# A change to a kernel

A Trainium2 kernel in Tile for eight cores. Each change is traced through the code before it is run; then its result is given, and at the end why.

## The inputs

From the reference program:

~~~python
kernel_name = 'mk_cond_resid_d2_seqx_r4_3ade89'
~~~

The reference program's inputs, by name, type and shape, before any split over the cores:

~~~text
x: bfloat16 [128, 64, 1024]
cond_128: bfloat16 [128, 128]
fside_S_0: bfloat16 [64]
L0_cond_weight: bfloat16 [64, 16, 9]
L0_cond_c_weight: bfloat16 [64, 128]
L1_cond_W0: bfloat16 [128, 128]
L1_cond_b0: bfloat16 [128]
L1_cond_W1: bfloat16 [128, 128]
L1_cond_b1: bfloat16 [128]
L1_cond_W2: bfloat16 [128, 8]
L1_cond_b2: bfloat16 [8]
L1_cond_weight: bfloat16 [8, 64, 64, 1]
L1_cond_bias_k: bfloat16 [8, 64]
~~~

## The kernel

This version passes the check below.

~~~python
import numpy as np
from concourse import mybir, bass
from concourse.libnrt import PhysicalAddress, get_dma_mask_from_physical, logical_to_physical_core_id
BF = mybir.dt.bfloat16
F32 = mybir.dt.float32
ALU = mybir.AluOpType
ACTF = mybir.ActivationFunctionType
NP = 8
GROUPS = [(0, 1), (1, 2), (2, 4), (4, 8)]
def input_shard_spec():
    m = ("core_a", "core_b", "hbm")
    return {"x": (m, None, None), "cond_128": (m, None)}
def _phys(lg, arm):
    return logical_to_physical_core_id(lg, arm.node_id_4, trn_type="TRN2")
def _nbits(m):
    return bin(m).count("1")
def _store_order():
    items = []
    for i in range(NP):
        t = 8.0 + 2.9 * i
        items.append((t, 0, i))
        for r in range(1, 4):
            items.append((t + 2.5, r, i))
        for r in range(4, 8):
            items.append((max(t + 3.0, 8.0 + 2.0 + 5.0 * (i + 1)), r, i))
    return [(r, i) for _, r, i in sorted(items)]
def kernel(tc, ins, outs):
    nc = tc.nc
    out = outs[0]
    x = ins["x"]
    with (
        tc.sbuf_pool(name="const", bufs=1) as cp,
        tc.sbuf_pool(name="work", bufs=3) as wp,
        tc.psum_pool(name="pprep", bufs=2) as pprep,
        tc.psum_pool(name="pconv", bufs=4) as pconv,
        tc.psum_pool(name="pout", bufs=2) as pout,
    ):
        recv = [cp.tile([128, 7, 1024], BF, name=f"recv{i}") for i in range(NP)]
        res = [cp.tile([128, 1024], BF, name=f"res{i}") for i in range(NP)]
        xg = [cp.tile([128, 2 * (b - a), 1032], BF, name=f"xg{a}") for a, b in GROUPS]
        xt = [xg[g][:, 2 * (i - a) : 2 * (i - a) + 2] for i in range(NP) for g, (a, b) in enumerate(GROUPS) if a <= i < b]
        with tc.manual_schedule():
            _compute(tc, nc, ins, x, cp, wp, pprep, pconv, pout, res, xg, xt)
        pid = nc.sync.partition_id()
        with tc.collective(replica_groups=[list(range(8))], shared_outs=[r[:] for r in recv], sems=2 * NP) as cc:
            for arm in tc.SwitchCoreId([mybir.EngineType.Pool]):
                lgc = arm.logical
                r = lgc % 8
                dst = _phys(lgc - r, arm)
                pa = PhysicalAddress.from_phys(dst)
                if r != 0:
                    mask = get_dma_mask_from_physical(arm.pa.phys, dst)
                    for i in range(NP):
                        cc.remote_dma(
                            recv[i][:, r - 1], res[i][:], remote_sem=cc.sems[2 * i + (r >= 4)], pid=pa.pnc,
                            routing_id=pa.rid, dma_engine_mask=mask,
                        )
                else:
                    cc.wait_entry_barrier(synchronizes=[q[:] for q in recv])
                    for i in range(NP):
                        for cls, rr in ((0, range(1, 4)), (1, range(4, 8))):
                            n = sum(_nbits(get_dma_mask_from_physical(_phys(lgc + q, arm), arm.pa.phys)) for q in rr)
                            cc.wait_inc(cc.sems[2 * i + cls], n, acquire=[recv[i][:, rr[0] - 1 : rr[-1]]])
        with tc.If(pid == 0):
            for r, i in _store_order():
                b = (r * NP + i) * 2
                src = res[i][:] if r == 0 else recv[i][:, r - 1]
                dst = out[b : b + 2].rearrange("b c l -> (b c) l")
                cuts = (0, 512, 1024) if r == 0 and i == 0 else (0, 1024)
                for u, v in zip(cuts, cuts[1:]):
                    nc.sync.dma_start(out=dst[:, u:v], in_=src[:, u:v])
def _compute(tc, nc, ins, x, cp, wp, pprep, pconv, pout, res, xg, xt):
    c_sb = cp.tile([16, 128], BF, name="c_sb")
    nc.sync.dma_start(out=c_sb[:], in_=ins["cond_128"][:, :])
    w0 = cp.tile([128, 128], BF, name="w0")
    nc.sync.dma_start(out=w0[:], in_=ins["L1_cond_W0"][:, :])
    rows = cp.tile([1, 392], BF, name="rows")
    b0r, b1r, b2r, fsr = rows[:, 0:128], rows[:, 128:256], rows[:, 256:264], rows[:, 264:328]
    nc.sync.dma_start(out=b0r, in_=ins["L1_cond_b0"][:].unsqueeze(0))
    w1 = cp.tile([128, 128], BF, name="w1")
    nc.sync.dma_start(out=w1[:], in_=ins["L1_cond_W1"][:, :])
    nc.sync.dma_start(out=b1r, in_=ins["L1_cond_b1"][:].unsqueeze(0))
    w2 = cp.tile([128, 8], BF, name="w2")
    nc.sync.dma_start(out=w2[:], in_=ins["L1_cond_W2"][:, :])
    nc.sync.dma_start(out=b2r, in_=ins["L1_cond_b2"][:].unsqueeze(0))
    def load_x(g):
        a, b = GROUPS[g]
        nc.sync.dma_start(out=xg[g][0:64, :, 4:1028], in_=x[2 * a : 2 * b].rearrange("b c l -> c b l"))
    load_x(0)
    warm = cp.tile([128, 128], BF, name="warm")
    nc.vector.memset(warm[:], 0.0)
    dmy = cp.tile([1, 8], F32, name="dmy")
    nc.vector.memset(dmy[:], 0.0)
    dmy2 = cp.tile([1, 8], F32, name="dmy2")
    nc.scalar.activation(dmy2[:], dmy[:], ACTF.Gelu)
    ones = cp.tile([1, 16], BF, name="ones")
    nc.vector.memset(ones[:], 1.0)
    ident = cp.tile([128, 128], BF, name="ident")
    nc.gpsimd.memset(ident[:], 0.0)
    nc.gpsimd.affine_select(
        out=ident[:], in_=ident[:], pattern=[[-1, 128]], compare_op=ALU.not_equal, fill=1.0, base=0, channel_multiplier=1
    )
    wc = cp.tile([64, 144], BF, name="wc")
    nc.gpsimd.dma_start(out=wc[:], in_=ins["L0_cond_weight"][:, :, :].rearrange("o c k -> o (c k)"))
    cw = cp.tile([64, 128], BF, name="cw")
    nc.sync.dma_start(out=cw[:], in_=ins["L0_cond_c_weight"][:, :])
    wk = cp.tile([128, 4, 64], BF, name="wk")
    nc.sync.dma_start(
        out=wk[:].rearrange("p a i -> p (a i)"),
        in_=ins["L1_cond_weight"][:, :, :, :].rearrange("k (oh ol) i u -> (k oh) (ol i u)", ol=4),
    )
    load_x(1)
    bkl = cp.tile([128, 4], BF, name="bkl")
    nc.gpsimd.dma_start(out=fsr, in_=ins["fside_S_0"][:].unsqueeze(0))
    nc.gpsimd.dma_start(out=bkl[:], in_=ins["L1_cond_bias_k"][:, :].rearrange("k (oh ol) -> (k oh) ol", ol=4))
    for g in range(2, len(GROUPS)):
        load_x(g)
    for g in range(len(GROUPS)):
        nc.vector.memset(xg[g][:, :, 0:4], 0.0)
        nc.vector.memset(xg[g][:, :, 1028:1032], 0.0)
    at = cp.tile([128, NP, 128], BF, name="at")
    nc.vector.memset(at[:], 0.0)
    gm = cp.tile([64, 4], BF, name="gm")
    m16 = cp.tile([128, 16], BF, name="m16")
    idh = cp.tile([128, 64], F32, name="idh")
    with nc.allow_low_precision("sums of zeros and a single one"):
        nc.vector.tensor_reduce(
            gm[:], ident[0:64, 0:64].rearrange("p (r c) -> p r c", r=4), axis=mybir.AxisListType.X, op=ALU.add
        )
        nc.vector.tensor_reduce(m16[:], ident[:].rearrange("p (k o) -> p o k", o=16), axis=mybir.AxisListType.X, op=ALU.add)
    nc.vector.tensor_tensor(idh[:], ident[:, 0:64], ident[:, 64:128], op=ALU.add)
    wcm = cp.tile([64, 4, 144], BF, name="wcm")
    wcv = wcm[:].rearrange("p r (c k) -> p k (r c)", k=9)
    def shift(i, eng, u=0, v=1031, ss=slice(0, 2)):
        eng.tensor_copy(xt[i][64:128, ss, u:v], xt[i][0:64, ss, u + 1 : v + 1])
    def ps(shape):
        return pprep.tile(shape, F32, tag="prep", name="prep")
    mm = nc.tensor.matmul
    wps = ps([128, 128])
    def warmup(n):
        for _ in range(n):
            mm(wps[:], lhsT=warm[:], rhs=warm[:], start=True, stop=True)
    cT_p = ps([128, 16])
    cT = cp.tile([128, 16], BF, name="cT")
    h_p = ps([128, 16])
    h1 = cp.tile([128, 16], BF, name="h1")
    h2_p = ps([128, 16])
    h2 = cp.tile([128, 16], BF, name="h2")
    lg = ps([16, 8])
    warmup(15)
    mm(cT_p[:], lhsT=c_sb[:], rhs=ident[0:16, 0:16], start=True, stop=True)
    nc.vector.tensor_copy(cT[:], cT_p[:])
    nc.vector.tensor_tensor(
        wcm[:], wc[:].unsqueeze(1).to_broadcast([64, 4, 144]), gm[:].unsqueeze(2).to_broadcast([64, 4, 144]), op=ALU.mult
    )
    warmup(3)
    mm(h_p[:], lhsT=w0[:], rhs=cT[:], start=True, stop=False)
    warmup(1)
    mm(h_p[:], lhsT=b0r, rhs=ones[:], start=False, stop=True)
    nc.scalar.activation(h1[:], h_p[:], ACTF.Gelu)
    warmup(4)
    mm(h2_p[:], lhsT=w1[:], rhs=h1[:], start=True, stop=False)
    warmup(1)
    mm(h2_p[:], lhsT=b1r, rhs=ones[:], start=False, stop=True)
    nc.scalar.activation(h2[:], h2_p[:], ACTF.Gelu)
    warmup(4)
    mm(lg[:], lhsT=h2[:], rhs=w2[:], start=True, stop=False)
    warmup(2)
    mm(lg[:], lhsT=ones[:], rhs=b2r, start=False, stop=True)
    warmup(5)
    lw_p = ps([128, 5, 64])
    for k in range(9):
        a, j = divmod(k, 2)
        o = lw_p[64 * j : 64 * j + 64, a]
        mm(o, lhsT=wcv[:, k], rhs=ident[0:64, 0:64], start=True, stop=(k != 4))
        if k == 4:
            mm(o, lhsT=ident[0:64, 0:64], rhs=ident[0:64, 0:64], start=False, stop=True)
    nm = cp.tile([16, 1], F32, name="nm")
    nc.vector.tensor_reduce(nm[:], lg[:], axis=mybir.AxisListType.X, op=ALU.max)
    d = cp.tile([16, 8], F32, name="d")
    nc.vector.tensor_scalar(d[:], lg[:], nm[:], None, op0=ALU.subtract)
    t = cp.tile([16, 8], F32, name="t")
    nc.scalar.activation(t[:], d[:], ACTF.Tanh, scale=0.5)
    lw = cp.tile([128, 5, 64], BF, name="lw")
    nc.scalar.copy(lw[:, 0:4], lw_p[:, 0:4])
    nc.scalar.copy(lw[0:64, 4], lw_p[0:64, 4])
    den = cp.tile([16, 8], F32, name="den")
    nc.vector.tensor_scalar(den[:], t[:], -1.0, 1.0, op0=ALU.mult, op1=ALU.add)
    rden = cp.tile([16, 8], F32, name="rden")
    nc.vector.reciprocal(rden[:], den[:])
    shift(0, nc.gpsimd, 0, 520, slice(1, 2))
    shift(0, nc.vector, 0, 520, slice(0, 1))
    e = cp.tile([16, 8], F32, name="e")
    se = cp.tile([16, 1], F32, name="se")
    nc.vector.scalar_tensor_tensor(e[:], t[:], 1.0, rden[:], op0=ALU.add, op1=ALU.mult, accum_out=se[:])
    rse = cp.tile([16, 1], F32, name="rse")
    nc.vector.reciprocal(rse[:], se[:])
    attr = cp.tile([16, 8, 16], BF, name="attr")
    nc.vector.tensor_scalar(attr[:], e[:].unsqueeze(2).to_broadcast([16, 8, 16]), rse[:], None, op0=ALU.mult)
    shift(0, nc.vector, 520, 1031)
    bkx = cp.tile([128, 16, 4], BF, name="bkx")
    nc.gpsimd.tensor_tensor(
        bkx[:], m16[:].unsqueeze(2).to_broadcast([128, 16, 4]), bkl[:].unsqueeze(1).to_broadcast([128, 16, 4]), op=ALU.mult
    )
    shift(1, nc.gpsimd)
    ys = [None] * NP
    def evac(eng, o, p, b):
        if eng == "a":
            nc.scalar.activation(o, p, ACTF.Identity, bias=b)
        else:
            nc.vector.tensor_scalar(o, p, b, None, op0=ALU.add)
    cpss = {}
    def conv_mm(i, u, v, taps=range(5)):
        if (i, u) not in cpss:
            cpss[i, u] = pconv.tile([128, 512], F32, name="cps")
        cps = cpss[i, u]
        for a in taps:
            kk = 128 if a < 4 else 64
            for s in range(2):
                mm(
                    cps[64 * s : 64 * s + 64, 0 : v - u], lhsT=lw[0:kk, a], rhs=xt[i][0:kk, s, u + 2 * a : v + 2 * a],
                    start=(a == 0), stop=(a == 4),
                )
    def conv_out(i, u, v, eng):
        if ys[i] is None:
            ys[i] = wp.tile([128, 1024], BF, name="y")
        evac(eng, ys[i][:, u:v], cpss[i, u][:, 0 : v - u], bias[:, i : i + 1])
    def stage2(i, u, v, eng):
        ops_ = pout.tile([128, 512], F32, name="ops")
        mm(ops_[:, 0 : v - u], lhsT=at[:, i], rhs=ys[i][:, u:v], start=True, stop=True)
        evac(eng, res[i][:, u:v], ops_[:, 0 : v - u], aggb[:, i : i + 1])
    conv_mm(0, 0, 256)
    cw_p = ps([128, 64])
    mm(cw_p[:], lhsT=cw[:], rhs=ident[0:64, 0:64], start=True, stop=True)
    cwT = cp.tile([128, 64], BF, name="cwT")
    nc.scalar.copy(cwT[:], cw_p[:])
    aT_p = ps([128, 16])
    mm(aT_p[:], lhsT=attr[:].rearrange("p k o -> p (k o)"), rhs=ident[0:16, 0:16], start=True, stop=True)
    R = cp.tile([128, 16, 16], BF, name="R")
    nc.vector.tensor_tensor(
        R[:], aT_p[:].unsqueeze(1).to_broadcast([128, 16, 16]), m16[:].unsqueeze(2).to_broadcast([128, 16, 16]), op=ALU.mult
    )
    attT = cp.tile([128, 16], BF, name="attT")
    nc.scalar.copy(attT[:], aT_p[:])
    conv_mm(0, 256, 512, (0, 1, 2))
    bi_p = ps([128, 8])
    cTs = cT[:].rearrange("p (a s) -> p s a", s=2)
    for s in range(2):
        o = bi_p[64 * s : 64 * s + 64]
        mm(o, lhsT=cwT[:], rhs=cTs[:, s], start=True, stop=False)
        mm(o, lhsT=fsr, rhs=ones[:, 0:8], start=False, stop=True)
    bias = cp.tile([128, 8], F32, name="bias")
    nc.scalar.copy(bias[:], bi_p[:])
    conv_out(0, 0, 256, "a")
    conv_mm(0, 256, 512, (3, 4))
    Rs = R[:].rearrange("p o (a s) -> p s o a", s=2)
    ag_p = ps([128, 4, 16, 8])
    for ol in range(4):
        for s in range(2):
            mm(ag_p[64 * s : 64 * s + 64, ol], lhsT=wk[:, ol], rhs=Rs[:, s], start=True, stop=True)
    ab_p = ps([128, 8])
    aTs = attT[:].rearrange("p (a s) -> p s a", s=2)
    for s in range(2):
        mm(ab_p[64 * s : 64 * s + 64], lhsT=bkx[:].rearrange("p a b -> p (a b)"), rhs=aTs[:, s], start=True, stop=True)
    aggb = cp.tile([128, 8], F32, name="aggb")
    def make_at(i):
        for s in range(2):
            q = slice(64 * s, 64 * s + 64)
            nc.vector.tensor_tensor(
                at[q, i, q].rearrange("p (h l) -> p l h", l=4), ag_p[q, :, :, i], idh[q].rearrange("p (h l) -> p l h", l=4), op=ALU.add
            )
    make_at(0)
    nc.scalar.copy(aggb[:], ab_p[:])
    conv_out(0, 256, 512, "v")
    conv_mm(0, 512, 768, (0, 1))
    stage2(0, 0, 256, "a")
    conv_mm(0, 512, 768, (2, 3, 4))
    stage2(0, 256, 512, "v")
    conv_mm(0, 768, 1024)
    conv_out(0, 512, 768, "a")
    conv_out(0, 768, 1024, "v")
    conv_mm(1, 0, 512)
    make_at(1)
    stage2(0, 512, 768, "a")
    stage2(0, 768, 1024, "v")
    conv_out(1, 0, 512, "a")
    for i in range(1, NP):
        if i + 1 < NP:
            shift(i + 1, nc.vector)
            make_at(i + 1)
        conv_mm(i, 512, 1024)
        conv_out(i, 512, 1024, "v")
        stage2(i, 0, 512, "a")
        if i + 1 < NP:
            conv_mm(i + 1, 0, 512)
            conv_out(i + 1, 0, 512, "a")
        stage2(i, 512, 1024, "v")
~~~

## The check

Each version is built for the chip and then run in the instruction-level simulator with its race detector on. The run must end, and the outputs must be finite and agree with the reference within bounds. A version can fail by a data race, a semaphore race, a deadlock, NaN or inf, wrong values, a read of memory that it has not written, or a refusal by the build. The simulator fills memory that was never written with NaN and refuses most reads of bytes that still belong to an earlier tile. Tile gives a tile its slot at its first write; tiles of one tag take their slots in the order in which the code first writes them, while other ready work may be reordered; a deadlock over slots is found when the kernel is built.

## Change 1, to the kernel above

~~~diff
--- before.py
+++ after.py
@@ -74,15 +74,15 @@
     nc.sync.dma_start(out=c_sb[:], in_=ins["cond_128"][:, :])
     w0 = cp.tile([128, 128], BF, name="w0")
     nc.sync.dma_start(out=w0[:], in_=ins["L1_cond_W0"][:, :])
-    rows = cp.tile([1, 392], BF, name="rows")
-    b0r, b1r, b2r, fsr = rows[:, 0:128], rows[:, 128:256], rows[:, 256:264], rows[:, 264:328]
-    nc.sync.dma_start(out=b0r, in_=ins["L1_cond_b0"][:].unsqueeze(0))
+    bc = cp.tile([128, 2], BF, name="bc")
+    rows = cp.tile([1, 72], BF, name="rows")
+    b2r, fsr = rows[:, 0:8], rows[:, 8:72]
+    nc.sync.dma_start(out=bc[:, 0:1], in_=ins["L1_cond_b0"][:].unsqueeze(1))
     w1 = cp.tile([128, 128], BF, name="w1")
     nc.sync.dma_start(out=w1[:], in_=ins["L1_cond_W1"][:, :])
-    nc.sync.dma_start(out=b1r, in_=ins["L1_cond_b1"][:].unsqueeze(0))
+    nc.sync.dma_start(out=bc[:, 1:2], in_=ins["L1_cond_b1"][:].unsqueeze(1))
     w2 = cp.tile([128, 8], BF, name="w2")
     nc.sync.dma_start(out=w2[:], in_=ins["L1_cond_W2"][:, :])
-    nc.sync.dma_start(out=b2r, in_=ins["L1_cond_b2"][:].unsqueeze(0))
     def load_x(g):
         a, b = GROUPS[g]
         nc.sync.dma_start(out=xg[g][0:64, :, 4:1028], in_=x[2 * a : 2 * b].rearrange("b c l -> c b l"))
@@ -95,11 +95,14 @@
     nc.scalar.activation(dmy2[:], dmy[:], ACTF.Gelu)
     ones = cp.tile([1, 16], BF, name="ones")
     nc.vector.memset(ones[:], 1.0)
+    half = cp.tile([16, 8], F32, name="half")
+    nc.vector.memset(half[:], 0.5)
     ident = cp.tile([128, 128], BF, name="ident")
     nc.gpsimd.memset(ident[:], 0.0)
     nc.gpsimd.affine_select(
         out=ident[:], in_=ident[:], pattern=[[-1, 128]], compare_op=ALU.not_equal, fill=1.0, base=0, channel_multiplier=1
     )
+    nc.gpsimd.dma_start(out=b2r, in_=ins["L1_cond_b2"][:].unsqueeze(0))
     wc = cp.tile([64, 144], BF, name="wc")
     nc.gpsimd.dma_start(out=wc[:], in_=ins["L0_cond_weight"][:, :, :].rearrange("o c k -> o (c k)"))
     cw = cp.tile([64, 128], BF, name="cw")
@@ -147,27 +150,24 @@
     h2_p = ps([128, 16])
     h2 = cp.tile([128, 16], BF, name="h2")
     lg = ps([16, 8])
+    def make_wcm(eng, r):
+        n = r.stop - r.start
+        eng.tensor_tensor(
+            wcm[:, r], wc[:].unsqueeze(1).to_broadcast([64, n, 144]), gm[:, r].unsqueeze(2).to_broadcast([64, n, 144]), op=ALU.mult
+        )
     warmup(15)
     mm(cT_p[:], lhsT=c_sb[:], rhs=ident[0:16, 0:16], start=True, stop=True)
     nc.vector.tensor_copy(cT[:], cT_p[:])
-    nc.vector.tensor_tensor(
-        wcm[:], wc[:].unsqueeze(1).to_broadcast([64, 4, 144]), gm[:].unsqueeze(2).to_broadcast([64, 4, 144]), op=ALU.mult
-    )
-    warmup(3)
-    mm(h_p[:], lhsT=w0[:], rhs=cT[:], start=True, stop=False)
-    warmup(1)
-    mm(h_p[:], lhsT=b0r, rhs=ones[:], start=False, stop=True)
-    nc.scalar.activation(h1[:], h_p[:], ACTF.Gelu)
     warmup(4)
-    mm(h2_p[:], lhsT=w1[:], rhs=h1[:], start=True, stop=False)
-    warmup(1)
-    mm(h2_p[:], lhsT=b1r, rhs=ones[:], start=False, stop=True)
-    nc.scalar.activation(h2[:], h2_p[:], ACTF.Gelu)
-    warmup(4)
+    mm(h_p[:], lhsT=w0[:], rhs=cT[:], start=True, stop=True)
+    nc.scalar.activation(h1[:], h_p[:], ACTF.Gelu, bias=bc[:, 0:1])
+    warmup(6)
+    mm(h2_p[:], lhsT=w1[:], rhs=h1[:], start=True, stop=True)
+    nc.scalar.activation(h2[:], h2_p[:], ACTF.Gelu, bias=bc[:, 1:2])
+    warmup(5)
     mm(lg[:], lhsT=h2[:], rhs=w2[:], start=True, stop=False)
-    warmup(2)
     mm(lg[:], lhsT=ones[:], rhs=b2r, start=False, stop=True)
-    warmup(5)
+    warmup(9)
     lw_p = ps([128, 5, 64])
     for k in range(9):
         a, j = divmod(k, 2)
@@ -176,27 +176,28 @@
         if k == 4:
             mm(o, lhsT=ident[0:64, 0:64], rhs=ident[0:64, 0:64], start=False, stop=True)
     nm = cp.tile([16, 1], F32, name="nm")
-    nc.vector.tensor_reduce(nm[:], lg[:], axis=mybir.AxisListType.X, op=ALU.max)
     d = cp.tile([16, 8], F32, name="d")
-    nc.vector.tensor_scalar(d[:], lg[:], nm[:], None, op0=ALU.subtract)
+    nc.vector.tensor_tensor_reduce(d[:], lg[:], half[:], 1.0, -3.0e38, op0=ALU.mult, op1=ALU.max, accum_out=nm[:])
     t = cp.tile([16, 8], F32, name="t")
-    nc.scalar.activation(t[:], d[:], ACTF.Tanh, scale=0.5)
+    nc.scalar.activation(t[:], lg[:], ACTF.Tanh, bias=nm[:], scale=-0.5)
+    make_wcm(nc.gpsimd, slice(2, 4))
+    make_wcm(nc.vector, slice(0, 2))
     lw = cp.tile([128, 5, 64], BF, name="lw")
     nc.scalar.copy(lw[:, 0:4], lw_p[:, 0:4])
     nc.scalar.copy(lw[0:64, 4], lw_p[0:64, 4])
     den = cp.tile([16, 8], F32, name="den")
-    nc.vector.tensor_scalar(den[:], t[:], -1.0, 1.0, op0=ALU.mult, op1=ALU.add)
+    nc.vector.tensor_scalar(den[:], t[:], 1.0, None, op0=ALU.add)
     rden = cp.tile([16, 8], F32, name="rden")
     nc.vector.reciprocal(rden[:], den[:])
     shift(0, nc.gpsimd, 0, 520, slice(1, 2))
     shift(0, nc.vector, 0, 520, slice(0, 1))
-    e = cp.tile([16, 8], F32, name="e")
+    num = cp.tile([16, 8], F32, name="num")
     se = cp.tile([16, 1], F32, name="se")
-    nc.vector.scalar_tensor_tensor(e[:], t[:], 1.0, rden[:], op0=ALU.add, op1=ALU.mult, accum_out=se[:])
+    nc.vector.scalar_tensor_tensor(num[:], t[:], 1.0, rden[:], op0=ALU.subtract, op1=ALU.mult, accum_out=se[:])
     rse = cp.tile([16, 1], F32, name="rse")
     nc.vector.reciprocal(rse[:], se[:])
     attr = cp.tile([16, 8, 16], BF, name="attr")
-    nc.vector.tensor_scalar(attr[:], e[:].unsqueeze(2).to_broadcast([16, 8, 16]), rse[:], None, op0=ALU.mult)
+    nc.vector.tensor_scalar(attr[:], num[:].unsqueeze(2).to_broadcast([16, 8, 16]), rse[:], None, op0=ALU.mult)
     shift(0, nc.vector, 520, 1031)
     bkx = cp.tile([128, 16, 4], BF, name="bkx")
     nc.gpsimd.tensor_tensor(
@@ -229,20 +230,18 @@
         ops_ = pout.tile([128, 512], F32, name="ops")
         mm(ops_[:, 0 : v - u], lhsT=at[:, i], rhs=ys[i][:, u:v], start=True, stop=True)
         evac(eng, res[i][:, u:v], ops_[:, 0 : v - u], aggb[:, i : i + 1])
-    conv_mm(0, 0, 256)
     cw_p = ps([128, 64])
     mm(cw_p[:], lhsT=cw[:], rhs=ident[0:64, 0:64], start=True, stop=True)
     cwT = cp.tile([128, 64], BF, name="cwT")
     nc.scalar.copy(cwT[:], cw_p[:])
+    warmup(8)
+    conv_mm(0, 0, 256, (0, 1, 2))
     aT_p = ps([128, 16])
     mm(aT_p[:], lhsT=attr[:].rearrange("p k o -> p (k o)"), rhs=ident[0:16, 0:16], start=True, stop=True)
     R = cp.tile([128, 16, 16], BF, name="R")
     nc.vector.tensor_tensor(
         R[:], aT_p[:].unsqueeze(1).to_broadcast([128, 16, 16]), m16[:].unsqueeze(2).to_broadcast([128, 16, 16]), op=ALU.mult
     )
-    attT = cp.tile([128, 16], BF, name="attT")
-    nc.scalar.copy(attT[:], aT_p[:])
-    conv_mm(0, 256, 512, (0, 1, 2))
     bi_p = ps([128, 8])
     cTs = cT[:].rearrange("p (a s) -> p s a", s=2)
     for s in range(2):
@@ -251,8 +250,11 @@
         mm(o, lhsT=fsr, rhs=ones[:, 0:8], start=False, stop=True)
     bias = cp.tile([128, 8], F32, name="bias")
     nc.scalar.copy(bias[:], bi_p[:])
+    conv_mm(0, 0, 256, (3, 4))
+    attT = cp.tile([128, 16], BF, name="attT")
+    nc.scalar.copy(attT[:], aT_p[:])
+    conv_mm(0, 256, 512)
     conv_out(0, 0, 256, "a")
-    conv_mm(0, 256, 512, (3, 4))
     Rs = R[:].rearrange("p o (a s) -> p s o a", s=2)
     ag_p = ps([128, 4, 16, 8])
     for ol in range(4):
@@ -271,7 +273,7 @@
             )
     make_at(0)
     nc.scalar.copy(aggb[:], ab_p[:])
-    conv_out(0, 256, 512, "v")
+    conv_out(0, 256, 512, "a")
     conv_mm(0, 512, 768, (0, 1))
     stage2(0, 0, 256, "a")
     conv_mm(0, 512, 768, (2, 3, 4))
~~~

### Trace

1. Hunks in order.
 - Hunk 1: `rows` shrinks to [1, 72]; a new `bc` [128, 2] takes `b0` and `b1` as columns; the `b2r` load leaves the sync queue.
 - Hunk 2: adds `half` [16, 8] F32, memset to 0.5; loads `b2r` on gpsimd.
 - Hunk 3: adds the helper `make_wcm`; drops the full-size write of `wcm`; the two bias matmuls become activation biases; warmup counts change.
 - Hunk 4: replaces the max and subtract by `tensor_tensor_reduce` with `half`; tanh takes `bias=nm[:]`, `scale=-0.5`; two `make_wcm` calls appear after the tanh; `den` and `num` change sign forms.
 - Hunk 5: moves `conv_mm(0, 0, 256)` and splits it; adds `warmup(8)` after `cw_p`; moves `attT` later.
 - Hunk 6: `conv_mm(0, 0, 256, (3, 4))`, `attT` and a full `conv_mm(0, 256, 512)` now follow `bias`.
 - Hunk 7: the second evacuation changes from "v" to "a".

2. Hunk 1, operands. `bc[:, 0:1]` is written by a DMA from `b0` with shape [128, 1], and `bc[:, 1:2]` likewise from `b1`. Both come before the Gelu activations. A ScalarE bias may be a [128, 1] per-partition pointer. `h_p` has 128 partitions of hidden units, since `lhsT=w0` puts the 128 columns of `w0` on the output partitions. The old term `b0r` as lhsT [1, 128] with `ones` [1, 16] also added b0 per output partition. The values agree.

3. Hunk 1, slices of `rows`. `b2r` is 0:8 and `fsr` is 8:72, which is 64 wide, as 264:328 was. `fsr` is still loaded by gpsimd. `b2r` is loaded by gpsimd before the `lg` matmul in the code. No remaining line names `b0r` or `b1r`.

4. Hunk 4, arithmetic. `nm` = max over the row of 0.5·lg, because the product with `half` is reduced by max from -3.0e38. The tanh gives t' = tanh(max/2 − lg/2), the negative of the old t. Then `den` = t' + 1 equals the old 1 − t. `num` = (t' − 1)/den = −(1 + t)/(1 − t), the old e negated. `se` is negated too, so `num`·`rse` is the old quotient. t' lies in [0, 1], so `den` lies in [1, 2], and `se` includes −1 for the row's maximum, so neither reciprocal meets zero. The values close.

5. Hunk 4, operand legality. `tensor_tensor_reduce` reads `lg` from PSUM and `half` from SBUF. The Trainium skill's PSUM page allows VectorE one tensor input from PSUM, and here there is one. The tanh reads `lg` in PSUM with an SBUF [16, 1] bias. Nothing is refused on that ground.

6. Hunks 3 and 4, `wcm`. Who writes `wcm` before its first read? The definition is `wcm = cp.tile([64, 4, 144], BF, name="wcm")`, and `wcv` is a rearranged view of that same tile. No memset touches it. Before the change the writer was `nc.vector.tensor_tensor(wcm[:], ...)` straight after the `cT` copy, ahead of the loop. The diff removes that line and puts in its place only `def make_wcm(eng, r)`, which issues nothing when it is defined.

7. The calls are `make_wcm(nc.gpsimd, slice(2, 4))` and `make_wcm(nc.vector, slice(0, 2))`, both after `nc.scalar.activation(t[:], lg[:], ACTF.Tanh, ...)`. The code order is `warmup(9)`, then `lw_p = ps([128, 5, 64])`, then the loop `for k in range(9)`, then `nm`, `d`, `t`, then the two calls.
 Loop by hand:
 - k = 0: a = 0, j = 0; output `lw_p[0:64, 0]`, `lhsT=wcv[:, 0]`, all 64 (r, c) columns of `wcm` at tap 0.
 - k = 4: a = 2, j = 0; output `lw_p[0:64, 2]`, `wcv[:, 4]`, then the identity added on top.
 - k = 8: a = 4, j = 0; output `lw_p[0:64, 4]`, `wcv[:, 8]`.
 All nine read `wcm`, and none is preceded by a write of it.

8. Could the scheduler place `make_wcm` ahead of the loop? Dependencies are tracked from the traced order: the loop's reads come first and the writes second, so the edge is write-after-read, which holds the writes back until the matmuls have read. There is no edge by which the matmuls would wait for the writes. `wcm` gets its slot at its first write, which is this later one, so at k = 0 the tile holds nothing written. The read is of memory that was never written, on every schedule. If it were let through, the NaN fill would travel into `lw` and every convolution.

9. Hunks 3 to 5, the "prep" tag, two slots. `wps` is written at `warmup(15)` and now lives until `warmup(8)`, after `cw_p`. `cT_p`, `h_p`, `h2_p` and `lg` in turn use the other slot, each predecessor being read before the next first write. At `lw_p`, `wps` is live and `lg` still has its readers later in the code: the reduce and the tanh. Does this deadlock? `lw_p` must wait for `lg` to be released. The reduce needs `lg` and `half`, and the tanh needs `lg` and `nm`; neither needs `lw_p`, and they run on VectorE and ScalarE. Other ready work may go ahead of the waiting first write, so `lg` can be released and `lw_p` follow. A scheduler bound strictly to the written order under `tc.manual_schedule()` could stick here; the printed lines do not settle that.

10. The rest of the tag. `cw_p` takes a slot after the `lw` copies, with `wps` in the other. After `warmup(8)` the slot of `wps` is free; `aT_p` and `bi_p` are then the two live tiles, and `cw_p` was read by the `cwT` copy before. `attT` reads `aT_p` before `ag_p` is first written, and `bias` has read `bi_p` by then. No third live tile arises.

11. Hunks 5 to 7, accumulation. `conv_mm(0, 0, 256, (0, 1, 2))` starts at a = 0 and (3, 4) ends with stop at a = 4, on the tile kept in `cpss[0, 0]`; the tiles between them are separate ones, and two live tiles never share a bank. `conv_out(0, 0, 256, "a")` follows the last tap and reads `bias`, written above it. The "a" evacuation of 256:512 is a legal ScalarE activation with a [128, 1] bias. These close.

12. Weighing. The `wcm` read at k = 0 is certain on every schedule: its only writers follow it in the code and no edge can bring them forward. The slot wait at `lw_p` is only possible and seems to resolve through VectorE and ScalarE. The forecast is that the change fails by a read of `wcm` before anything has written it; the nearest rivals are a slot deadlock at `lw_p` and the same unwritten bytes surfacing as NaN.

Verdict before the run: it reads memory that it has not written, or goes out of bounds (chance of passing: 3 in 100).

### Result

The version read memory that it had not written, or went out of bounds.

~~~text
concourse.bass_interp.WorkerFailure: Worker process crashed during simulation: 1 (exit code 1), 2 (exit code 1), 3 (exit code 1), 5 (exit code 1), 6 (exit code 1), 7 (exit code 1), 8 (exit code 1)
Worker 1 raised RuntimeError: Attempt to read data for sbuf tensor wcm_188 (id: 46) accessed memory that's uninitialized
(The other workers' errors are in this exception's `raised`, and on stderr.)
~~~

## Trying a fix

Steps 6 to 8 found this fault. The `wcm_188` of the message is `wcm`, read through `wcv[:, k]` before both `make_wcm` calls. A repair has to issue both before the `k` loop; directly before `lw_p` suffices, since `wc` and `gm` are already written there.

~~~diff
--- before.py
+++ after.py
@@ -169,4 +169,6 @@
     mm(lg[:], lhsT=ones[:], rhs=b2r, start=False, stop=True)
     warmup(9)
+    make_wcm(nc.gpsimd, slice(2, 4))
+    make_wcm(nc.vector, slice(0, 2))
     lw_p = ps([128, 5, 64])
     for k in range(9):
@@ -181,6 +183,4 @@
     t = cp.tile([16, 8], F32, name="t")
     nc.scalar.activation(t[:], lg[:], ACTF.Tanh, bias=nm[:], scale=-0.5)
-    make_wcm(nc.gpsimd, slice(2, 4))
-    make_wcm(nc.vector, slice(0, 2))
     lw = cp.tile([128, 5, 64], BF, name="lw")
     nc.scalar.copy(lw[:, 0:4], lw_p[:, 0:4])
~~~

The slices 0:2 and 2:4 cover all four rows of `wcm`, and the nine tap matmuls now wait for both writes. No tile or space is added. The slot wait of `lw_p` on `lg` remains, but the failing version was built with it, and the moved calls need neither tile. The softmax signs cancel as step 4 works out. What remains is a second fault behind the first, in the reduce or the later reordering, which seems unlikely. Chance of passing: 88 in 100.

The patched version passed the check.

The pass confirms that both writes of `wcm` now precede the nine tap matmuls; the patched version was not run on a chip. The patch cures the fault and keeps the split between the two engines. It gives up one order of the change: VectorE's share of `wcm` is now written ahead of `tensor_tensor_reduce`. Moving `lw_p` and its loop below the two calls would keep that order.

## Why change 1 failed

The rule is that memory never written may as a rule not be read; it comes from the stated check. Dependencies follow the code's order, so a later write waits for an earlier read, and no edge makes that read wait. Before the change, the full write `nc.vector.tensor_tensor(wcm[:], ...)` after the `cT` copy protected the loop.

A chip would likely be harmed: by the code's order the matmuls consume bytes of `wcm` that this run never wrote, so the conv weights can be wrong. This is inferred from the code and was not run.

The trace in hindsight. The forecast was right. Step 6 decided it, by finding that the `def` issues nothing, and step 7 by placing the calls after the loop.

Step 9's "`cT_p`, `h_p`, `h2_p` and `lg` in turn use the other slot" holds: `wps` keeps one slot until `warmup(8)`, so the other serves these four, and then `lw_p` and `cw_p`.

Step 9 left a deadlock at `lw_p` open. The first result settles it for the failing version, whose build finished before the simulation began. The patched version keeps the same wait of `lw_p` on `lg`, and it passed. Step 8's NaN route was not run, as the read was refused first.

To carry over. When a write is moved into a helper function, find the helper's calls, not its definition, and check that they precede the first read of the tile, views under another name such as `wcv` included.
